# Two transformer layers with attention and routed experts on one core

A Trainium2 kernel in raw Bass, and a series of changes to it. Each change is traced through the code, then its result is given.

The program is unrolled by Python loops into one instruction stream per engine; `Eng.did` adds one to the engine's semaphore per marked instruction, `Arrivals` adds 16 per DMA, and `need` makes an engine wait for such marks. The first layer computes differential attention over eight batches of 512 tokens, then sends rows to chosen experts through indirect DMAs. The second layer walks 256 units of batch, head pair and query block: `scores1` multiplies on the tensor engine into `pS` and applies Exp, `normalise` scales on Pool, `turn` transposes, and `values` multiplies with `v1` into `bank[2]`. `project1`, `route1`, `gate` and `down` finish that layer and add into `x`, which is then stored. The large buffers `ar1` and `ar2` are reused by successive phases, with marks such as `hid_done`, `p_free`, `q_free` and `z_free` guarding the reuse.

## The inputs

The reference program's inputs, by name, type and shape:

~~~text
L0_attn_x: float32 [8, 512, 128]
L0_attn_Wq: float32 [128, 128]
L0_attn_bq: float32 [128]
L0_attn_Wk: float32 [128, 128]
L0_attn_bk: float32 [128]
L0_attn_Wv: float32 [128, 128]
L0_attn_bv: float32 [128]
L0_attn_Wp: float32 [128, 128]
L0_attn_bp: float32 [128]
L0_attn_lambda_q1: float32 [8, 1, 8]
L0_attn_lambda_k1: float32 [8, 1, 8]
L0_attn_lambda_q2: float32 [8, 1, 8]
L0_attn_lambda_k2: float32 [8, 1, 8]
L0_ffn_router_weight: float32 [8, 128]
L0_ffn_ff_pre_act_weight: float32 [8, 512, 128]
L0_ffn_gate_weight: float32 [8, 512, 128]
L0_ffn_ff_post_act_weight: float32 [8, 128, 512]
L1_attn_W_K: float32 [16, 64, 128]
L1_attn_W_Q: float32 [16, 64, 128]
L1_attn_W_V: float32 [16, 64, 128]
L1_attn_W_O: float32 [128, 1024]
L1_ffn_router_w: float32 [128, 8]
L1_ffn_router_bias: float32 []
L1_ffn_gate_w: float32 [8, 128, 64]
L1_ffn_up_w: float32 [8, 128, 64]
L1_ffn_down_w: float32 [8, 64, 128]
L1_ffn_s_gate_w: float32 [128, 256]
L1_ffn_s_up_w: float32 [128, 256]
L1_ffn_s_down_w: float32 [256, 128]
~~~

## The kernel

This version passes the check below. Parts that the changes do not touch are left out, as marked.

~~~python
from itertools import chain
import numpy as np
import concourse.bass as bass
from concourse import mybir
from concourse.alu_op_type import AluOpType as ALU
F32 = mybir.dt.float32
BF16 = mybir.dt.bfloat16
I32 = mybir.dt.int32
U32 = mybir.dt.uint32
ACT = mybir.ActivationFunctionType
AX = mybir.AxisListType
NB = 8
NT = 32
E = 8
CAP = 1280
LIST = 4096
CH = 256
NCH = 39
ROWS = NCH * CH
EPS = 1.1920929e-07
LN_EPS = 1e-5
NEG = -1e10
class Eng:
    def __init__(self, nc, eng, name):
        self.e = eng
        self.sem = nc.alloc_semaphore("done_" + name)
        self.n = 0
        self.seen = {}
    def did(self, ins):
        self.n += 1
        ins.then_inc(self.sem, 1)
        return (self.sem, self.n)
    def need(self, *marks):
        for m in marks:
            if m is None:
                continue
            sem, val = m
            key = sem.name if hasattr(sem, "name") else id(sem)
            if self.seen.get(key, 0) < val:
                self.e.wait_ge(sem, val)
                self.seen[key] = val
class Arrivals:
    def __init__(self, nc, name):
        self.sem = nc.alloc_semaphore(name)
        self.n = 0
    def add(self, ins):
        self.n += 16
        ins.then_inc(self.sem, 16)
        return (self.sem, self.n)
def program(nc, T, out):
    pe, dve, act, pool, sp = (Eng(nc, e, n) for e, n in (
        (nc.tensor, "pe"), (nc.vector, "dve"), (nc.scalar, "act"), (nc.gpsimd, "pool"), (nc.sync, "sp")))
    V, S, G, M = nc.vector, nc.scalar, nc.gpsimd, nc.tensor
    def sb(name, shape, dt=F32):
        return nc.alloc_sbuf_tensor(name, shape, dt)
    def dram(name, shape, dt=F32):
        return nc.dram_tensor(name, shape, dt, kind="Internal").ap()
    x = sb("x", [128, NT, 128])
    identf = sb("identf", [128, 128])
    identb = sb("identb", [128, 128], BF16)
    onesf = sb("onesf", [128, 128])
    ustrict = sb("ustrict", [128, 128])
    maskb = sb("maskb", [128, 128], BF16)
    mhalf = sb("mhalf", [128, 32])
    w0 = sb("w0", [128, 4, 128])
    bqk = sb("bqk", [128, 2])
    bvp = sb("bvp", [128, 2, 128])
    lam = sb("lam", [8, 4, 8])
    lamw = sb("lamw", [8, 32])
    nlv = sb("nlv", [128, 1])
    ar1 = sb("ar1", [128, 16384])
    ar2 = sb("ar2", [128, 8192])
    xn = sb("xn", [128, 4, 128])
    xnT = [sb(f"xnT{i}", [128, 512]) for i in range(2)]
    ln_sets = [[sb(f"ln_{n}{i}", [128, *d]) for n, d in (("st", (4, 6)), ("mv", (4, 2)), ("ve", (4,)), ("rs", (4,)))]
               for i in range(2)]
    bank = [nc.alloc_psum_tensor(f"bank{i}", [128, 512], F32) for i in range(4)]
    pS = [nc.alloc_psum_tensor(f"pS{i}", [128, 1024], F32) for i in range(2)]
    misc = bank[3]
    misc_free = [None]
    xin = T["x"].rearrange("(t p) d -> p t d", p=128)
    ax = [Arrivals(nc, f"ax{b}") for b in range(NB)]
    aw = Arrivals(nc, "aw")
    for b in range(1):
        t_x0 = ax[b].add(nc.sync.dma_start(x[:, 4 * b:4 * b + 4, :], xin[:, 4 * b:4 * b + 4, :]))
    got_x = [t_x0]
    for dst, src in ((w0, "W0"), (bqk, "bqk"), (bvp, "bvp"), (lam, "lam")):
        got_w = aw.add(nc.sync.dma_start(dst[tuple(slice(None) for _ in dst.shape)], T[src]))
    for b in range(1, NB):
        got_x.append(ax[b].add(nc.sync.dma_start(x[:, 4 * b:4 * b + 4, :], xin[:, 4 * b:4 * b + 4, :])))
    c0 = pool.did(G.memset(identf[:, :], 0.0))
    c1 = pool.did(G.memset(identb[:, :], 0.0))
    c2 = pool.did(G.memset(onesf[:, :], 1.0))
    c3 = pool.did(G.memset(mhalf[:, :], -0.5))
    pool.need(c0)
    G_id = pool.did(G.affine_select(out=identf[:, :], in_=identf[:, :], compare_op=ALU.not_equal, fill=1.0,
                                    base=0, pattern=[[-1, 128]], channel_multiplier=1))
    pool.need(c1)
    G_idb = pool.did(G.affine_select(out=identb[:, :], in_=identb[:, :], compare_op=ALU.not_equal, fill=1.0,
                                     base=0, pattern=[[-1, 128]], channel_multiplier=1))
    rt0 = sb("rt0", [128, E])
# ... lines 102 to 115 left out
    kw_ = [sb(f"kw{n}", [128, NT]) for n in range(2)]
    sidx = [sb(f"sidx{n}", [128, NT], U32) for n in range(2)]
    idx = [sb(f"idx{n}", [128, NT], U32) for n in range(2)]
    widx, ridx = sb("widx", [128, NCH], U32), sb("ridx", [128, 2 * NCH], U32)
    segm = sb("segm", [128, 256])
    xs = [sb(f"xs{i}", [128, 4, 128]) for i in range(2)]
    xsT = sb("xsT", [128, 512])
    zrow = sb("zrow", [128, 512])
    wv1, wo1 = sb("wv1", [128, 1024]), sb("wo1", [128, 8, 128])
    gw1, uw1, dw1 = sb("gw1", [128, 768]), sb("uw1", [128, 768]), sb("dw1", [128, 6, 128])
    rt1, rb1 = sb("rt1", [128, E]), sb("rb1", [128, 1])
    nm1, den1, rd1 = (sb(n, [128, 8]) for n in ("nm1", "den1", "rd1"))
    xT4 = sb("xT4", [128, 4096])
    wq1 = xT4[0:64, 0:2048].rearrange("p (h d) -> p h d", h=16)
    wk1 = xT4[0:64, 2048:4096].rearrange("p (h d) -> p h d", h=16)
    a_wl1 = Arrivals(nc, "a_wl1")
    for t_, n in ((wv1, "wv1"), (wo1, "wo1"), (gw1, "gw1"), (uw1, "uw1"), (dw1, "dw1"), (rt1, "rt1"), (rb1, "rb1")):
        got_w1 = a_wl1.add(nc.sync.dma_start(t_[tuple(slice(None) for _ in t_.shape)], T[n]))
    a_wqk = Arrivals(nc, "a_wqk")
    for t_, n in ((wq1, "wq1"), (wk1, "wk1")):
        got_wqk = a_wqk.add(nc.sync.dma_start(t_, T[n]))
    k = pool.did(G.memset(maskb[:, :], 0.0))
    pool.need(k)
    c_mask = pool.did(G.affine_select(out=maskb[:, :], in_=maskb[:, :], compare_op=ALU.is_ge, fill=NEG,
                                      base=0, pattern=[[-1, 128]], channel_multiplier=1))
    rows_in = dram("rows_in", [E * LIST, 128])
    rows_out = dram("rows_out", [ROWS + 1, 128])
    pool.need(c2)
    c_us = pool.did(G.affine_select(out=ustrict[:, :], in_=onesf[:, :], compare_op=ALU.is_gt, fill=0.0,
                                    base=0, pattern=[[1, 128]], channel_multiplier=-1))
    k_zero = pool.did(G.memset(zrow[:, :], 0.0))
    act.need(k_zero)
    k_zrow = Arrivals(nc, "a_zr").add(nc.scalar.dma_start(rows_out[ROWS:ROWS + 1, :], zrow[0:1, 0:128]))
    k = dve.did(V.memset(segm[:, :], 1.0))
    dve.need(k)
    c_seg = dve.did(V.memset(segm[:, 0:256:NT], 0.0))
    c_seg = dve.did(V.memset(rsum[:, 0, :], 0.0))
    xn_free = [None]
    def ln_stats(b, ready, i=0):
        stt, mv, ve, rstd = ln_sets[i]
        dve.need(ready)
        for t in range(4):
            k = dve.did(V.bn_stats(stt[:, t, :], x[:, 4 * b + t, :]))
        dve.need(k)
        for t in range(4):
            k = dve.did(V.bn_aggr(mv[:, t, :], stt[:, t, :]))
        dve.need(k)
        k = dve.did(V.tensor_scalar(ve[:, :], mv[:, :, 1], LN_EPS, None, ALU.add))
        pool.need(k, c3)
        return pool.did(G.tensor_tensor(rstd[:, :], ve[:, :], mhalf[:, 0:4], ALU.pow))
    def ln_apply(b, k_rstd, dst, free, i=0):
        mv, rstd = ln_sets[i][1], ln_sets[i][3]
        dve.need(k_rstd, free)
        for t in range(4):
            k = dve.did(V.tensor_scalar(dst[:, t, :], x[:, 4 * b + t, :], mv[:, t, 0:1], rstd[:, t:t + 1],
                                        ALU.subtract, ALU.mult))
        return k
    def transpose_tiles(srcs, ready):
        pe.need(ready, misc_free[0], G_id)
        for t, s in enumerate(srcs):
            ins = M.transpose(misc[:, 128 * t:128 * t + 128], s, identf[:, :])
        return pe.did(ins)
    ab = ar1[:, :].bitcast(BF16).rearrange("p (r s h n) -> p r s h n", r=2, s=2, h=16)
    qst = [ab[:, i, 0] for i in range(2)]
    kst = [ab[:, i, 1] for i in range(2)]
    vst = [ar2[:, 2048 * i:2048 * i + 2048].rearrange("p (k h c) -> p k h c", k=4, h=16) for i in range(2)]
    NPT = 8
    pt = [ar2[:, 4096 + 512 * i:4096 + 512 * i + 512] for i in range(NPT)]
    qkp = [sb(f"qkp{i}", [128, 3, 512], BF16) for i in range(2)]
    res = sb("res", [128, 512])
# ... lines 186 to 198 left out
    one_pair = float(np.frombuffer(np.uint32(0x3F803F80).tobytes(), np.float32)[0])
    flat = ar1[:, :].rearrange("p (r s f) -> p r s f", r=2, s=2)
    z_stack, z_v = [], []
    for i in range(2):
# ... lines 203 to 207 left out
        z_stack.append((a, b_, c))
        v0 = dve.did(V.memset(ar2[:, 2048 * i:2048 * i + 2048], 0.0))
        dve.need(v0)
        z_v.append(dve.did(V.memset(vst[i][:, :, :, 8:9], 1.0)))
# ... lines 212 to 215 left out
    dve.need(k)
    k = dve.did(V.tensor_reduce(lamw[:, 16:18], lamw[:, 0:16].rearrange("p (a d) -> p a d", a=2), AX.X, ALU.add))
    dve.need(k)
    k = dve.did(V.tensor_scalar(lamw[:, 18:20], lamw[:, 16:18], 5.0, None, ALU.min))
    act.need(k)
    k = act.did(S.activation(lamw[:, 20:22], lamw[:, 18:20], ACT.Exp))
    dve.need(k)
    k = dve.did(V.tensor_tensor(lamw[:, 22:23], lamw[:, 20:21], lamw[:, 21:22], ALU.subtract))
    dve.need(k)
    k = dve.did(V.tensor_scalar(lamw[:, 23:24], lamw[:, 22:23], 0.8, -1.0 / 8, ALU.add, ALU.mult))
    pe.need(k, c2)
    k = pe.did(M.matmul(misc[:, 0:1], onesf[0:8, :], lamw[:, 23:24], start=True, stop=True))
    dve.need(k)
    k_nlv = dve.did(V.tensor_copy(nlv[:, :], misc[:, 0:1]))
    misc_free[0] = k_nlv
    st = {"xnT_free": [None, None], "qkp_free": [None, None], "res_free": None, "v_ready": [None] * NB,
          "stack_ready": [None] * NB, "st_done": [None] * NB, "s_done": [None] * NB, "pv_done": [None] * NB,
          "x_done": [None] * NB}
    def prep(b):
        i = b % 2
# ... lines 236 to 249 left out
        for n in range(2):
            pe.need(k_T, misc_free[0], got_w)
            k = pe.did(M.matmul(misc[:, :], w0[:, n, :], xnT[i][:, :], start=True, stop=True))
            act.need(k, st["qkp_free"][n])
            k1 = act.did(S.activation(qkp[n][:, 0, :], misc[:, :], ACT.Identity, bias=bqk[:, n:n + 1]))
            dve.need(k1, st["res_free"])
            k2 = dve.did(V.scalar_tensor_tensor(res[:, :], misc[:, :], bqk[:, n:n + 1], qkp[n][:, 0, :],
# ... lines 257 to 263 left out
            if n == 0:
                sp.need(k1, k4, st["dq_free"][i] if "dq_free" in st else None)
                for a in range(3):
                    w = a_dq[i].add(nc.sync.dma_start(dq[i][:, 8 * a:8 * a + 8, :], qkp[0][:, a, :]))
                st["qkp_free"][0] = w
                yield
                sp.need(w, *z_stack[i], st["st_done"][b - 2] if b >= 2 else None)
                for g in range(3):
                    w = a_qs[i].add(nc.sync.dma_start(qst[i][24 * g:24 * g + 24, :, :],
                                                      dq[i].rearrange("h c n -> c h n")))
                k_qs = w
            else:
                sp.need(k1, k4)
                for a in range(5):
# ... lines 278 to 287 left out
        for t in range(4):
            ins = M.matmul(misc[:, 128 * t:128 * t + 128], xnT[i][:, 128 * t:128 * t + 128], w0[:, 2, :],
                           start=True, stop=True)
        k = pe.did(ins)
        st["xnT_free"][i] = k
        dve.need(k, z_v[i], st["pv_done"][b - 2] if b >= 2 else None)
        k = dve.did(V.tensor_tensor(vst[i][:, :, :, 0:8],
                                    misc[:, :].rearrange("p (t h d) -> p t h d", t=4, h=16),
# ... lines 296 to 304 left out
    def scores(Gr, j, halves=(0, 1)):
        b, g = Gr // 4, Gr % 4
        h = 4 * g + j
        for half in halves:
# ... lines 309 to 311 left out
            for q in range(2):
                qb = 2 * half + q
                ins = M.matmul(pS[s][:, 512 * q:512 * q + 512], qst[b % 2][0:96, h, 128 * qb:128 * qb + 128],
                               kst[b % 2][0:96, h, :], start=True, stop=True)
            k = pe.did(ins)
            dve.need(k, mx_free[Gr % 2])
            c = 4 * j + 2 * half
            pS_free[s] = dve.did(V.tensor_reduce(mx[Gr % 2][:, c:c + 2],
                                                 pS[s][:, :].rearrange("p (a n) -> p a n", a=2),
                                                 AX.X, ALU.max, negate=True))
        mx_ready[Gr] = pS_free[s]
        if g == 3 and j == 3:
            st["s_done"][b] = k
    mp_free, mT_free, m_ready = [None, None], [None, None], {}
    def shift_parts(Gr):
        i = Gr % 2
        mv_ = mx[i][:, :].rearrange("p (j q) -> p q j", j=4)
        dve.need(mx_ready[Gr], mp_free[i])
        k = dve.did(V.tensor_copy(mp[i][:, :, 0:4], mv_))
        dve.need(k)
        k = dve.did(V.tensor_tensor(mr[:, :, :], mv_, mp[i][:, :, 0:4], ALU.subtract))
        mx_free[i] = k
        dve.need(k)
        k = dve.did(V.tensor_copy(mp[i][:, :, 4:8], mr[:, :, :]))
        dve.need(k)
        return dve.did(V.tensor_tensor(mp[i][:, :, 8:12], mr[:, :, :], mp[i][:, :, 4:8], ALU.subtract))
    def shift_rows(Gr, ready):
# ... lines 339 to 341 left out
        for q in range(4):
            ins = M.transpose(mb[0:12, 128 * q:128 * q + 128], mp[i][:, q, :], identb[:, :])
        k = pe.did(ins)
        mp_free[i] = k
# ... lines 346 to 350 left out
        mT_free[i] = w
        sp.need(w, st["st_done"][b - 2] if b >= 2 else None)
        m_ready[Gr] = a_ms[i].add(nc.sync.dma_start(qst[b % 2][96:99, 4 * g:4 * g + 4, :],
                                                    dm[i].rearrange("(a j) n -> a j n", a=3)))
# ... lines 355 to 360 left out
    def st_exp(Gr, kb, j):
# ... lines 362 to 367 left out
        k = pe.did(M.matmul(bST[s][:, :], kst[b % 2][0:99, h, 128 * kb:128 * kb + 128], qst[b % 2][0:99, h, :],
                            start=True, stop=True))
        if (g, kb, j) == (3, 3, 3):
            st["st_done"][b] = k
        act.need(k, pt_free[p])
        bST_free[s] = act.did(S.activation(pt[p], bST[s][:, :], ACT.Exp, scale=8 ** -0.5))
        pt_ready[(Gr, kb, j)] = (p, bST_free[s])
    def pv(Gr, kb, j):
        b, g = Gr // 4, Gr % 4
        p, ready = pt_ready.pop((Gr, kb, j))
        pe.need(st["v_ready"][b], bO_free[0], ready)
        k = pt_free[p] = pe.did(M.matmul(bO[32 * j:32 * j + 32, :], vst[b % 2][:, kb, 4 * g + j, :], pt[p],
                                         start=(kb == 0), stop=(kb == 3)))
        if (kb, j) == (3, 3):
            if g == 3:
                st["pv_done"][b] = k
            st["o_done"] = k
    oT_free = [None]
    att_free = [None, None]
    def take_values():
        act.need(st["o_done"], oT_free[0])
        bO_free[0] = act.did(S.copy(oT[:, :], bO[:, :]))
# ... lines 390 to 431 left out
    def clear(b, half):
        sp.need(k_zero)
        rows = rows_in.rearrange("(e n) d -> e n d", e=E)[4 * half:4 * half + 4, 512 * b:512 * b + 512, :]
        k_clear[b] = a_zero[b].add(nc.sync.dma_start(rows.rearrange("e (p r) d -> p e (r d)", p=128),
                                                     zrow[:, None, :].broadcast_to([128, 4, 512])))
    sc_done, xsT_free = [None] * NB, [None]
    k_sel = [None] * NB
    def over(a, b):
        return a[:, 4 * b:4 * b + 4, None].broadcast_to([128, 4, E])
    def logits(b, ready, xT, w):
        B = slice(4 * b, 4 * b + 4)
# ... lines 443 to 453 left out
    def likely(b, ready):
        B = slice(4 * b, 4 * b + 4)
        yield
        dve.need(ready)
        k = dve.did(V.tensor_reduce(r32[1][:, B], rd[:, B, :], AX.X, ALU.add))
        dve.need(k)
        k = dve.did(V.reciprocal(r32[2][:, B], r32[1][:, B]))
        dve.need(k)
        k = dve.did(V.tensor_tensor(rp[:, B, :], rd[:, B, :], over(r32[2], b), ALU.mult))
        dve.need(k)
    def flat(a, b):
        return a[:, 4 * b:4 * b + 4, :].rearrange("p t e -> p (t e)")
    def chosen(b, pr, K):
        B = slice(4 * b, 4 * b + 4)
# ... lines 468 to 539 left out
    NG = 4 * NB
# ... lines 541 to 659 left out
    def twice(a):
        return a[:, :, None].broadcast_to(pair)
# ... lines 662 to 664 left out
    dve.need(k, k2)
    k2 = dve.did(V.tensor_tensor(loc2, loc2, twice(t_n), ALU.min))
    dve.need(k2)
    k_ri = dve.did(V.scalar_tensor_tensor(ridx[:, :].rearrange("p (c j) -> p c j", j=2), twice(t_e), float(LIST), loc2,
                                          ALU.mult, ALU.add))
    NWS = 4
    wx = [ar2[:, 1536 * i:1536 * i + 1536].rearrange("p (m f) -> p m f", m=3) for i in range(NWS)]
    xe = [ar1[:, 256 * i:256 * i + 256].rearrange("p (t d) -> p t d", d=128) for i in range(NWS)]
    xeT = [ar1[:, 1024 + 256 * i:1280 + 256 * i] for i in range(2)]
    hT = [[ar1[:, 2048 + 1024 * i + 256 * f:2304 + 1024 * i + 256 * f] for f in range(4)] for i in range(2)]
    sg = [ar1[:, 4096 + 256 * i:4352 + 256 * i] for i in range(4)]
    eo = [ar1[:, 5120 + 256 * i:5376 + 256 * i] for i in range(2)]
    a_wx, a_xe = ([Arrivals(nc, f"a_{n}{i}") for i in range(NWS)] for n in ("wx", "xe"))
    a_eo = [Arrivals(nc, f"a_eo{i}") for i in range(2)]
# ... lines 679 to 681 left out
    def fetch_rows(n):
        i = n % NWS
        pool.need(k_ri, sc_done[NB - 1], sc_done[NB - 2], xe_free.get(n - NWS), st["st_done"][NB - 1])
        for j in range(2):
            xe_ready[n] = a_xe[i].add(G.indirect_dma_start(
                xe[i][:, j, :], None, rows_in,
                bass.IndirectOffsetOnAxis(ap=ridx[:, 2 * n + j:2 * n + j + 1], axis=0)))
    def fetch_weights(n):
        i = n % NWS
        pool.need(k_wi, wx_free.get(n - NWS), st["pv_done"][NB - 1])
        wx_ready[n] = a_wx[i].add(G.indirect_dma_start(
            ar2[:, 1536 * i:1536 * i + 1536], None, wx_rows,
            bass.IndirectOffsetOnAxis(ap=widx[:, n:n + 1], axis=0)))
    def turn_rows(n):
        pe.need(xe_ready[n], row_free[0])
        for t in range(2):
            ins = M.transpose(row_bank[:, 128 * t:128 * t + 128], xe[n % NWS][:, t, :], identf[:, :])
        k = xe_free[n] = pe.did(ins)
        act.need(k, xeT_free.get(n - 2))
        row_free[0] = xeT_ready[n] = act.did(S.copy(xeT[n % 2], row_bank[:, 0:CH]))
# ... lines 702 to 706 left out
    def hidden(n, f):
        W = wx[n % NWS]
        pe.need(wx_ready[n], xeT_ready[n], pg_free[f])
        r = xeT[n % 2]
        M.matmul(pg[f][:, 0:CH], W[:, 0, 128 * f:128 * f + 128], r, start=True, stop=True)
        k = pe.did(M.matmul(pg[f][:, CH:2 * CH], W[:, 1, 128 * f:128 * f + 128], r, start=True, stop=True))
        act.need(k, sg_free[f])
        k2 = act.did(S.activation(sg[f], pg[f][:, CH:2 * CH], ACT.Silu))
# ... lines 715 to 719 left out
    def outward(n):
        i = n % 2
        W = wx[n % NWS][:, 2, :].rearrange("p (f d) -> p f d", f=4)
        pe.need(hT_ready[n], po_free[i])
        for t in range(2):
            for f in range(4):
                ins = M.matmul(po[i][:, 128 * t:128 * t + 128], hT[i][f][:, 128 * t:128 * t + 128], W[:, f, :],
                               start=(f == 0), stop=(f == 3))
        k = hT_free[i] = wx_free[n] = st["hid_done"] = pe.did(ins)
        dve.need(k, eo_free[i])
        k2 = po_free[i] = dve.did(V.tensor_copy(eo[i], po[i][:, 0:CH]))
# ... lines 731 to 734 left out
    def every(a):
        return a[:, :, None].broadcast_to([128, E, NT])
    def by_expert(a):
        return a.rearrange("p t e -> p e t")
    def by_tile(a):
        return a.rearrange("p e t -> p t e")
    def capacity():
        every_t = [128, NT, E]
        k = dve.did(V.tensor_tensor(rd, rp, rsel, ALU.mult))
        dve.need(k)
        k = dve.did(V.tensor_reduce(r32[0][:, :], rd, AX.X, ALU.add))
        dve.need(k)
        k = dve.did(V.tensor_scalar(r32[1][:, :], r32[0][:, :], EPS, None, ALU.max))
        dve.need(k)
        k = dve.did(V.reciprocal(r32[2][:, :], r32[1][:, :]))
# ... lines 750 to 756 left out
        def count(ready):
            dve.need(ready)
            return dve.did(V.tensor_reduce(cnt, eg, AX.X, ALU.add))
        def spread(ready):
            pe.need(ready, misc_free[0])
            return pe.did(M.matmul(misc[:, 0:8], onesf[:, :], cnt, start=True, stop=True))
        for bit in range(29, -1, -1):
            dve.need(k, k_tau)
            k = dve.did(V.tensor_scalar(cand.bitcast(I32), tau.bitcast(I32), 1 << bit, None, ALU.bitwise_or))
            dve.need(k)
            k = count(dve.did(V.tensor_tensor(eg, ewm, every(cand), ALU.is_ge)))
            yield
            k = spread(k)
            yield
            dve.need(k)
            k = misc_free[0] = dve.did(V.scalar_tensor_tensor(hit, misc[:, 0:8], CAP - 0.5, cand, ALU.is_ge, ALU.mult))
            dve.need(k)
            k_tau = dve.did(V.tensor_tensor(tau, tau, hit, ALU.max))
        dve.need(k_tau)
        k = dve.did(V.tensor_tensor(eg, ewm, every(tau), ALU.is_gt))
# ... lines 777 to 784 left out
        pe.need(kq, misc_free[0])
        M.matmul(misc[:, 0:256], ustrict[:, :], af, start=True, stop=True)
        k = pe.did(M.matmul(misc[:, 256:512], onesf[:, :], af, start=True, stop=True))
        dve.need(k, c_seg)
        k = dve.did(V.tensor_tensor_scan(escan, segm[:, :], misc[:, 256:512], 0.0, ALU.mult, ALU.add))
# ... lines 790 to 808 left out
        for n in range(2):
# ... lines 810 to 814 left out
            dve.need(k1)
            k1 = dve.did(V.tensor_reduce(r32[0][:, :], rd, AX.X, ALU.add))
            dve.need(k2)
            k2 = dve.did(V.tensor_reduce(kw_[n][:, :], rq, AX.X, ALU.add))
            dve.need(k1, k2)
            k = dve.did(V.tensor_scalar(idx[n][:, :], r32[0][:, :], float(ROWS), None, ALU.add))
# ... lines 821 to 824 left out
        dve.need(k, k1)
        k1 = dve.did(V.tensor_scalar(r32[1][:, :], r32[0][:, :], EPS, None, ALU.max))
        dve.need(k1)
        k1 = dve.did(V.reciprocal(r32[2][:, :], r32[1][:, :]))
# ... lines 829 to 859 left out
    for _ in cap:
        pass
    k_idx, k_w = kept["idx"], kept["w"]
    NGR = 8
    gat = [[ar2[:, 6144 + 256 * i + 128 * n:6272 + 256 * i + 128 * n] for n in range(2)] for i in range(NGR)]
    a_ga = [Arrivals(nc, f"a_ga{i}") for i in range(NGR)]
    gat_free = [st["pv_done"][NB - 1]] * NGR
    pool.need(*eo_free, k_zrow, k_idx)
    def fetch(b, t):
        i = (4 * b + t) % NGR
        pool.need(gat_free[i])
        for n in range(2):
            w = a_ga[i].add(G.indirect_dma_start(
                gat[i][n], None, rows_out, bass.IndirectOffsetOnAxis(ap=idx[n][:, 4 * b + t:4 * b + t + 1], axis=0)))
            yield w
    def combine(b, t, w):
        i, c = (4 * b + t) % NGR, 4 * b + t
        dve.need(w, k_w)
        k = dve.did(V.scalar_tensor_tensor(x[:, c, :], gat[i][0], kw_[0][:, c:c + 1], x[:, c, :], ALU.mult, ALU.add))
        dve.need(k)
        gat_free[i] = st["x_done"][b] = dve.did(V.scalar_tensor_tensor(
            x[:, c, :], gat[i][1], kw_[1][:, c:c + 1], x[:, c, :], ALU.mult, ALU.add))
    def returned(b):
        ws = []
        for t in range(4):
            for w in fetch(b, t):
                yield
            ws.append(w)
        for t in range(4):
            combine(b, t, ws[t])
            yield
    for _ in returned(0):
        pass
    zT = ar2[:, 0:4096].rearrange("p (r n) -> p r n", r=8)
    v1 = [ar1[:, 4096 * i:4096 * i + 4096].rearrange("p (k f) -> p k f", k=4) for i in range(2)]
    yT = [[ar1[:, 8192 + 1024 * i + 512 * a:8704 + 1024 * i + 512 * a] for a in range(2)] for i in range(2)]
    NP, NQ = 8, 4
    pr_ = [ar1[:, 10240 + 512 * i:10752 + 512 * i] for i in range(NP)]
    pT = [ar1[:, 14336 + 512 * i:14848 + 512 * i] for i in range(NQ)]
    old1 = [hT_free[0], hT_free[1], *eo_free]
    bank2_free = [row_free[0]]
    xT1 = xnT
    xT1_free, v1_free = [st["xnT_free"][0], st["xnT_free"][1]], [None, None]
    xT1_ready, v1_ready = {}, {}
    st["x_done1"] = [None] * NB
    def turn_batch(b, dst, free):
        k = ln_stats(b, st["x_done"][b])
        yield
        k = ln_apply(b, k, xn, xn_free[0])
        yield
        k = transpose_tiles([xn[:, t, :] for t in range(4)], k)
        xn_free[0] = k
        act.need(k, free)
        misc_free[0] = k = act.did(S.copy(dst, misc[:, :]))
        return k
    def prep1(b):
        i = b % 2
        xT1_ready[b] = k = yield from turn_batch(b, xT1[i][:, :], xT1_free[i])
        yield
        for t in range(4):
            for n in range(2):
                pe.need(k, misc_free[0], got_w1)
                k1 = pe.did(M.matmul(misc[:, :], xT1[i][:, 128 * t:128 * t + 128], wv1[:, 512 * n:512 * n + 512],
                                     start=True, stop=True))
                e_ = act if n else dve
                e_.need(k1, v1_free[i], *old1)
                o = v1[i][:, t, 512 * n:512 * n + 512]
                misc_free[0] = e_.did(S.copy(o, misc[:, :]) if n else V.tensor_copy(o, misc[:, :]))
                v1_ready.setdefault(b, []).append(misc_free[0])
                yield
    y_ready, y_free = {}, [None, None]
    def heads(b, r, a):
        i = (8 * b + r) % 2
        pe.need(xT1_ready[b], misc_free[0], k_mh)
        k = pe.did(M.matmul(misc[:, :], mh[r // 2][:, 128 * (2 * (r % 2) + a):128 * (2 * (r % 2) + a) + 128], xT1[b % 2][:, :], start=True, stop=True))
        dve.need(k, y_free[i], *old1)
        misc_free[0] = y_ready[(b, r, a)] = dve.did(V.tensor_copy(yT[i][a], misc[:, :]))
    e_ready, p_ready, p_free, q_ready, q_free = {}, {}, [None] * NP, {}, [None] * NQ
    s1_free = [[pg_free[0], pg_free[1]], [pg_free[2], pg_free[3]]]
    tt_free = [po_free[0], po_free[1]]
    o1_free = [bank2_free[0]]
    nm_free, rd_free = [None] * 8, [None] * 8
    def scores1(u, b, r, qb, a):
        s, w = u % 2, 128 * (qb + 1)
        i = (8 * b + r) % 2
        pe.need(y_ready[(b, r, a)], s1_free[s][a], *([st["hid_done"]] if u < 2 else []), c_mask)
        o = pS[s][:, 512 * a:512 * a + w]
        M.matmul(o, yT[i][a][:, 128 * qb:128 * qb + 128], xT1[b % 2][:, 0:w], start=True, stop=False)
        k = pe.did(M.matmul(o[:, w - 128:w], identb[:, :], maskb[:, :], start=False, stop=True))
        if qb == 3 and a == 1:
            y_free[i] = k
            if r == 7:
                xT1_free[b % 2] = k
        c = 2 * (u % 4) + a
        pi = (2 * u + a) % NP
        dve.need(k, nm_free[c])
        k = dve.did(V.tensor_reduce(nm1[:, c:c + 1], o, AX.X, ALU.max, negate=True))
        act.need(k, p_free[pi], rd_free[c])
        k = act.did(S.activation(pr_[pi][:, 0:w], o, ACT.Exp, bias=nm1[:, c:c + 1], accum_out=den1[:, c:c + 1]))
        s1_free[s][a] = nm_free[c] = e_ready[(u, a)] = k
    def normalise(u, qb):
        w, c = 128 * (qb + 1), 2 * (u % 4)
        dve.need(e_ready.pop((u, 0)), e_ready.pop((u, 1)), *[p_ready.get((u - 4, a)) for a in range(2)])
        k = dve.did(V.reciprocal(rd1[:, c:c + 2], den1[:, c:c + 2]))
        rd_free[c] = rd_free[c + 1] = k
        pool.need(k)
        for a in range(2):
            p = pr_[(2 * u + a) % NP][:, 0:w]
            p_ready[(u, a)] = pool.did(G.tensor_scalar(p, p, rd1[:, c + a:c + a + 1], 1.0, ALU.mult, ALU.mult))
    tbank = [bank[0], bank[1]]
    def turn(u, qb, a):
        w = 128 * (qb + 1)
        pi, qi = (2 * u + a) % NP, (2 * u + a) % NQ
        pe.need(p_ready[(u, a)], tt_free[a])
        for t in range(qb + 1):
            ins = M.transpose(tbank[a][:, 128 * t:128 * t + 128], pr_[pi][:, 128 * t:128 * t + 128], identf[:, :])
        k = p_free[pi] = pe.did(ins)
        e_ = dve if a else act
        e_.need(k, q_free[qi])
        o = pT[qi][:, 0:w]
        tt_free[a] = q_ready[(u, a)] = e_.did(V.tensor_copy(o, tbank[a][:, 0:w]) if a
                                              else S.copy(o, tbank[a][:, 0:w]))
    z_free = [None]
    def values(u, b, r, qb):
        pe.need(q_ready.pop((u, 0)), q_ready.pop((u, 1)), *v1_ready[b])
        if qb == 0:
            pe.need(o1_free[0])
        for t in range(qb + 1):
            for a in range(2):
                h = 2 * r + a
                ins = M.matmul(bank[2][64 * a:64 * a + 64, 128 * qb:128 * qb + 128], v1[b % 2][:, t, 64 * h:64 * h + 64],
                               pT[(2 * u + a) % NQ][:, 128 * t:128 * t + 128], start=(t == 0), stop=(t == qb))
        k = pe.did(ins)
        for a in range(2):
            q_free[(2 * u + a) % NQ] = k
        if qb == 3:
            act.need(k, z_free[0], k_wqk)
            o1_free[0] = act.did(S.copy(zT[:, r, :], bank[2][:, :]))
            if r == 7:
                v1_free[b % 2] = k
    def project1(b):
        ready = o1_free[0]
        for t in range(4):
            pe.need(ready, misc_free[0], got_w1)
            for r in range(8):
                ins = M.matmul(misc[:, 0:128], zT[:, r, 128 * t:128 * t + 128], wo1[:, r, :],
                               start=(r == 0), stop=(r == 7))
            k = z_free[0] = pe.did(ins)
            dve.need(k)
            xt = x[:, 4 * b + t, :]
            misc_free[0] = st["x_done1"][b] = dve.did(V.tensor_tensor(xt, misc[:, 0:128], xt, ALU.add))
            yield
    xT4_done, k_w1 = [None] * NB, [None] * NB
    def route1(b):
        B = slice(4 * b, 4 * b + 4)
        dst = xT4[:, 512 * b:512 * b + 512]
        k = ln_stats(b, st["x_done1"][b], 1)
        yield
        k = ln_apply(b, k, xs[0], xs_free[0], 1)
        yield
        k = xs_free[0] = transpose_tiles([xs[0][:, t, :] for t in range(4)], k)
        act.need(k)
        k = xT4_done[b] = misc_free[0] = act.did(S.copy(dst, misc[:, :]))
        yield
        yield from likely(b, logits(b, k, dst, rt1)[1])
        dve.need(got_w1)
        k = dve.did(V.tensor_scalar(rd[:, B, :], rp[:, B, :], rb1[:, 0:1], None, ALU.add))
        dve.need(k)
        k = yield from chosen(b, rd, 4)
        yield
        dve.need(k)
        k = dve.did(V.tensor_tensor(rq[:, B, :], rp[:, B, :], rsel[:, B, :], ALU.mult))
        dve.need(k)
        k = dve.did(V.tensor_reduce(r32[0][:, B], rq[:, B, :], AX.X, ALU.add))
        dve.need(k)
        k = dve.did(V.tensor_scalar(r32[1][:, B], r32[0][:, B], 1e-20, None, ALU.add))
        dve.need(k)
        k = dve.did(V.reciprocal(r32[2][:, B], r32[1][:, B]))
        dve.need(k)
        k_w1[b] = dve.did(V.tensor_tensor(rw[:, B, :], rq[:, B, :], over(r32[2], b), ALU.mult))
        yield
    xs_free = [sc_done[NB - 2]]
    work = prep1(0)
    for _ in range(3):
        next(work)
    for a in range(2):
        heads(0, 0, a)
    units = [(b, r, qb) for b in range(NB) for r in range(8) for qb in range(4)]
    NU = len(units)
    proj, back = iter(()), iter(())
    LN_, LT, LV = 1, 3, 4
    for u in range(NU + LV):
        if u < NU:
            b, r, qb = units[u]
            if r == 0 and qb == 0 and b + 1 < NB:
                back = returned(b + 1)
            scores1(u, b, r, qb, 0)
        if 0 <= u - LT < NU:
            turn(u - LT, units[u - LT][2], 0)
        if u < NU:
            if r == 2 and qb == 2 and b + 1 < NB:
                work = prep1(b + 1)
            next(back, None)
            if qb in (0, 3) or b == r == 0:
                next(work, None)
                if b == r == 0:
                    next(work, None)
            if qb in (0, 3):
                pass
            else:
                if r < 7:
                    heads(b, r + 1, qb - 1)
                elif b + 1 < NB:
                    for _ in work:
                        pass
                    heads(b + 1, 0, qb - 1)
            scores1(u, b, r, qb, 1)
        if 0 <= u - LN_ < NU:
            normalise(u - LN_, units[u - LN_][2])
        if 0 <= u - LT < NU:
            turn(u - LT, units[u - LT][2], 1)
        if 0 <= u - LV < NU:
            values(u - LV, *units[u - LV])
            if units[u - LV][1:] == (7, 3):
                proj = chain(proj, project1(units[u - LV][0]), route1(units[u - LV][0]))
        next(proj, None)
    s1_free = [s1_free[0][1], s1_free[1][1]]
    sr = [ar1[:, 768 * i:768 * i + 768] for i in range(2)]
    aa = [ar1[:, 2048 + 768 * i:2816 + 768 * i] for i in range(2)]
    aaT = [ar1[:, 4096 + 768 * i:4864 + 768 * i].rearrange("p (c n) -> p c n", c=6) for i in range(2)]
    g_free = [s1_free[0], s1_free[1]]
    h_free = [tt_free[0], tt_free[1]]
    sr_free, aa_free, aT4_free = [None, None], [None, None], [None, None]
    aa_ready, aT4_ready = {}, {}
    tr_free = [o1_free[0]]
    ar1_free = v1_free + [q_free[n] for n in range(NQ)]
    def gate(t):
        i = t % 2
        xt = xT4[:, 128 * t:128 * t + 128]
        pe.need(xT4_done[t // 4], g_free[i], h_free[i], s1_free[i])
        M.matmul(pS[i][:, 0:512], xt, gw1[:, 0:512], start=True, stop=True)
        k1 = pe.did(M.matmul(pS[i][:, 512:1024], xt, uw1[:, 0:512], start=True, stop=True))
        M.matmul(bank[i][:, 0:256], xt, gw1[:, 512:768], start=True, stop=True)
        k2 = pe.did(M.matmul(bank[i][:, 256:512], xt, uw1[:, 512:768], start=True, stop=True))
        act.need(k1, sr_free[i], *ar1_free)
        k1 = act.did(S.activation(sr[i][:, 0:512], pS[i][:, 0:512], ACT.Silu))
# ... lines 1106 to 1133 left out
    def down(t):
        i = t % 2
        pe.need(*aT4_ready.pop(t), misc_free[0])
        for c in range(6):
            ins = M.matmul(misc[:, 256:384], aaT[i][:, c, :], dw1[:, c, :], start=(c == 0), stop=(c == 5))
        k = aT4_free[i] = pe.did(ins)
        dve.need(k)
        misc_free[0] = k = dve.did(V.tensor_tensor(x[:, t, :], misc[:, 256:384], x[:, t, :], ALU.add))
        if t % 4 == 3:
            b = t // 4
            sp.need(k)
            done.append(a_out[b].add(nc.sync.dma_start(oview[:, 4 * b:4 * b + 4, :], x[:, 4 * b:4 * b + 4, :])))
    oview = out.rearrange("(t p) d -> p t d", p=128)
    a_out = [Arrivals(nc, f"a_out{b}") for b in range(NB)]
    done = []
    for t in range(NT + 2):
# ... lines 1150 to 1156 left out
        if t == 26:
            for _ in proj:
                pass
    sp.need(*done)
def layout(inputs):
# ... lines 1162 to 1184 left out
    def row(v):
        return np.broadcast_to(np.asarray(v, np.float32)[None], (128, len(v)))
    r["cst"] = c(np.concatenate([row(np.arange(NCH)), 128 * row(np.arange(2 * NCH)) + p, row(CH * np.arange(16)), p,
                                 row(LIST * np.arange(E)), row(np.tile([0] + [1] * 7, 4))], axis=1))
    return r
def kernel(**inputs):
    from concourse import bacc
    from concourse.bass_utils import run_bass_kernel_spmd
    arrays = layout(inputs)
    nc = bacc.Bacc("TRN2", target_bir_lowering=False, num_devices=1)
    T = {n: nc.dram_tensor("in_" + n, a.shape, mybir.dt.from_np(a.dtype), kind="ExternalInput").ap()
         for n, a in arrays.items()}
    out = nc.dram_tensor("out", (4096, 128), F32, kind="ExternalOutput").ap()
    program(nc, T, out)
    r = run_bass_kernel_spmd(nc, [{"in_" + n: a for n, a in arrays.items()}], core_ids=[0])
    return r.results[0]["out"].reshape(8, 512, 128)
~~~

## The check

Each version is built for the chip and then run in the instruction-level simulator with its race detector on. The run must end, and the outputs must be finite and agree with the reference within bounds. A version can fail by a data race (a PSUM bank conflict among them), a semaphore race, a deadlock, NaN or inf, wrong values, a read of memory that it has not written, or a refusal by the build. The simulator fills memory that was never written with NaN and refuses most reads of bytes that still belong to an earlier tile.

## Change 1, to the kernel above

~~~diff
--- before.py
+++ after.py
@@ -60,7 +60,7 @@
     identb = sb("identb", [128, 128], BF16)
     onesf = sb("onesf", [128, 128])
     ustrict = sb("ustrict", [128, 128])
-    maskb = sb("maskb", [128, 128], BF16)
+    maskf = sb("maskf", [128, 512])
     mhalf = sb("mhalf", [128, 32])
     w0 = sb("w0", [128, 4, 128])
     bqk = sb("bqk", [128, 2])
@@ -134,9 +134,9 @@
     a_wqk = Arrivals(nc, "a_wqk")
     for t_, n in ((wq1, "wq1"), (wk1, "wk1")):
         got_wqk = a_wqk.add(nc.sync.dma_start(t_, T[n]))
-    k = pool.did(G.memset(maskb[:, :], 0.0))
+    k = pool.did(G.memset(maskf[:, :], 0.0))
     pool.need(k)
-    c_mask = pool.did(G.affine_select(out=maskb[:, :], in_=maskb[:, :], compare_op=ALU.is_ge, fill=NEG,
+    c_mask = pool.did(G.affine_select(out=maskf[:, 384:512], in_=maskf[:, 384:512], compare_op=ALU.is_ge, fill=NEG,
                                       base=0, pattern=[[-1, 128]], channel_multiplier=1))
     rows_in = dram("rows_in", [E * LIST, 128])
     rows_out = dram("rows_out", [ROWS + 1, 128])
@@ -893,9 +893,11 @@
     zT = ar2[:, 0:4096].rearrange("p (r n) -> p r n", r=8)
     v1 = [ar1[:, 4096 * i:4096 * i + 4096].rearrange("p (k f) -> p k f", k=4) for i in range(2)]
     yT = [[ar1[:, 8192 + 1024 * i + 512 * a:8704 + 1024 * i + 512 * a] for a in range(2)] for i in range(2)]
-    NP, NQ = 8, 4
-    pr_ = [ar1[:, 10240 + 512 * i:10752 + 512 * i] for i in range(NP)]
-    pT = [ar1[:, 14336 + 512 * i:14848 + 512 * i] for i in range(NQ)]
+    NP, NQ = 10, 6
+    ORD = (0, 1, 2, 3)
+    ring = [ar1[:, 10240 + 512 * i:10752 + 512 * i] for i in range(12)] + [ar2[:, 4096 + 512 * i:4608 + 512 * i]
+                                                                          for i in range(4)]
+    pr_, pT = ring[:NP], ring[NP:NP + NQ]
     old1 = [hT_free[0], hT_free[1], *eo_free]
     bank2_free = [row_free[0]]
     xT1 = xnT
@@ -942,21 +944,22 @@
     def scores1(u, b, r, qb, a):
         s, w = u % 2, 128 * (qb + 1)
         i = (8 * b + r) % 2
-        pe.need(y_ready[(b, r, a)], s1_free[s][a], *([st["hid_done"]] if u < 2 else []), c_mask)
+        pe.need(y_ready[(b, r, a)], s1_free[s][a], *([st["hid_done"]] if u < 2 else []))
         o = pS[s][:, 512 * a:512 * a + w]
-        M.matmul(o, yT[i][a][:, 128 * qb:128 * qb + 128], xT1[b % 2][:, 0:w], start=True, stop=False)
-        k = pe.did(M.matmul(o[:, w - 128:w], identb[:, :], maskb[:, :], start=False, stop=True))
-        if qb == 3 and a == 1:
+        k = pe.did(M.matmul(o, yT[i][a][:, 128 * qb:128 * qb + 128], xT1[b % 2][:, 0:w], start=True, stop=True))
+        if qb == ORD[3] and a == 1:
             y_free[i] = k
             if r == 7:
                 xT1_free[b % 2] = k
         c = 2 * (u % 4) + a
         pi = (2 * u + a) % NP
-        dve.need(k, nm_free[c])
-        k = dve.did(V.tensor_reduce(nm1[:, c:c + 1], o, AX.X, ALU.max, negate=True))
-        act.need(k, p_free[pi], rd_free[c])
-        k = act.did(S.activation(pr_[pi][:, 0:w], o, ACT.Exp, bias=nm1[:, c:c + 1], accum_out=den1[:, c:c + 1]))
-        s1_free[s][a] = nm_free[c] = e_ready[(u, a)] = k
+        p = pr_[pi][:, 0:w]
+        dve.need(k, nm_free[c], p_free[pi], c_mask)
+        k = s1_free[s][a] = dve.did(V.tensor_tensor_reduce(p, o, maskf[:, 512 - w:512], -1.0, 3e38, ALU.add, ALU.min,
+                                                           accum_out=nm1[:, c:c + 1]))
+        act.need(k, rd_free[c])
+        nm_free[c] = e_ready[(u, a)] = act.did(S.activation(p, p, ACT.Exp, bias=nm1[:, c:c + 1], scale=-1.0,
+                                                            accum_out=den1[:, c:c + 1]))
     def normalise(u, qb):
         w, c = 128 * (qb + 1), 2 * (u % 4)
         dve.need(e_ready.pop((u, 0)), e_ready.pop((u, 1)), *[p_ready.get((u - 4, a)) for a in range(2)])
@@ -982,7 +985,7 @@
     z_free = [None]
     def values(u, b, r, qb):
         pe.need(q_ready.pop((u, 0)), q_ready.pop((u, 1)), *v1_ready[b])
-        if qb == 0:
+        if qb == ORD[0]:
             pe.need(o1_free[0])
         for t in range(qb + 1):
             for a in range(2):
@@ -992,7 +995,7 @@
         k = pe.did(ins)
         for a in range(2):
             q_free[(2 * u + a) % NQ] = k
-        if qb == 3:
+        if qb == ORD[3]:
             act.need(k, z_free[0], k_wqk)
             o1_free[0] = act.did(S.copy(zT[:, r, :], bank[2][:, :]))
             if r == 7:
@@ -1051,28 +1054,27 @@
     for u in range(NU + LV):
         if u < NU:
             b, r, qb = units[u]
-            if r == 0 and qb == 0 and b + 1 < NB:
+            n = u % 4
+            if r == 0 and n == 0 and b + 1 < NB:
                 back = returned(b + 1)
             scores1(u, b, r, qb, 0)
         if 0 <= u - LT < NU:
             turn(u - LT, units[u - LT][2], 0)
         if u < NU:
-            if r == 2 and qb == 2 and b + 1 < NB:
+            if r == 2 and n == 2 and b + 1 < NB:
                 work = prep1(b + 1)
             next(back, None)
-            if qb in (0, 3) or b == r == 0:
+            if n in (0, 3) or b == r == 0:
                 next(work, None)
                 if b == r == 0:
                     next(work, None)
-            if qb in (0, 3):
-                pass
-            else:
+            if n in (1, 2):
                 if r < 7:
-                    heads(b, r + 1, qb - 1)
+                    heads(b, r + 1, n - 1)
                 elif b + 1 < NB:
                     for _ in work:
                         pass
-                    heads(b + 1, 0, qb - 1)
+                    heads(b + 1, 0, n - 1)
             scores1(u, b, r, qb, 1)
         if 0 <= u - LN_ < NU:
             normalise(u - LN_, units[u - LN_][2])
@@ -1080,7 +1082,7 @@
             turn(u - LT, units[u - LT][2], 1)
         if 0 <= u - LV < NU:
             values(u - LV, *units[u - LV])
-            if units[u - LV][1:] == (7, 3):
+            if (u - LV) % 32 == 31:
                 proj = chain(proj, project1(units[u - LV][0]), route1(units[u - LV][0]))
         next(proj, None)
     s1_free = [s1_free[0][1], s1_free[1][1]]
~~~

The change moves the causal mask from a second matmul into a vector `tensor_tensor_reduce` with `maskf`, enlarges the `pr_` and `pT` rings, and keys the loop on `n`. Two things are to be checked: whether `p` and `nm1` hold the negated masked scores and their minimum, as Exp with `scale=-1.0` requires, and whether the `pT` slots in `ar2` are written only after the last read of `wx` there.

The DVE call adds `maskf[:, 512 - w:512]` to `o`, scales by -1.0 and reduces with `ALU.min` from 3e38: `p` is -(o + mask), and `nm1` is its row minimum. `maskf` is zero in columns 0 to 383 and triangular in 384 to 511, so every `w` puts the triangle on the last 128 keys. Exp forms exp(-p + nm1), which is 0 for masked keys. `dve.need(k, nm_free[c], p_free[pi], c_mask)` covers scores, mask and slot; ACT waits for the DVE mark, which as `s1_free` also ends the reads of `pS`.

`pT[2]` to `pT[5]` occupy `ar2` columns 4096 to 6143, inside `wx` slots 2 and 3, above `zT` and below `gat`. The last `wx` read is in `outward`, whose PE mark is `st["hid_done"]`; `scores1` waits for it when `u < 2`. `turn` starts at step 3, and its copy waits for a later PE mark `k`. A `pT` slot returns after three units, while `values` sets `q_free` one step after `turn`. All writes follow the reads.

Verdict: it passes the check.

Result: the version passed the check.

## Change 2, on top of change 1

~~~diff
--- before.py
+++ after.py
@@ -1047,10 +1047,10 @@
         next(work)
     for a in range(2):
         heads(0, 0, a)
-    units = [(b, r, qb) for b in range(NB) for r in range(8) for qb in range(4)]
+    units = [(b, r, qb) for b in range(NB) for r in range(8) for qb in ORD]
     NU = len(units)
     proj, back = iter(()), iter(())
-    LN_, LT, LV = 1, 3, 4
+    LN_, LT, LV = 1, 3, 5
     for u in range(NU + LV):
         if u < NU:
             b, r, qb = units[u]
~~~

The change draws the query-block order of `units` from `ORD` and raises `LV`, so that `values` runs five steps behind `scores1`. Two things are to be checked: whether every `pT` slot is read by `values` before `turn` writes it again, with `q_free` carrying that read, and whether `project1` has read all of `zT` under `z_free` before `values` of the next batch overwrites it.

`turn` for unit u runs in step u+3 and fills the two slots `(2 * u + a) % NQ`, with `NQ` equal to 6. The same indices return for unit u+3, whose `turn` runs in step u+6. `values` for unit u now runs in step u+5 and stores its PE mark in `q_free` for both slots. The copy in step u+6 therefore waits, through `e_.need(k, q_free[qi])`, for exactly that read. Three units fill the six slots, and no slot is needed twice.

`ORD` is `(0, 1, 2, 3)`, so batch b ends with unit 32b+31, which `values` reaches in step 32b+36. `project1` is chained there, and the `next(proj, None)` of steps 32b+36 to 32b+39 runs its four `t`, each updating `z_free[0]`. The next copy into `zT` comes from unit 32b+35, in step 32b+40, and `act.need(k, z_free[0], k_wqk)` names the fourth mark. Launch and overwrite both move with `LV`, and launches stay 32 steps apart, leaving 28 calls for `route1`, as many as in the passing version before.

Verdict: it passes the check.

Result: the version passed the check.

## Change 3, to the kernel above

~~~diff
--- before.py
+++ after.py
@@ -893,9 +893,11 @@
     zT = ar2[:, 0:4096].rearrange("p (r n) -> p r n", r=8)
     v1 = [ar1[:, 4096 * i:4096 * i + 4096].rearrange("p (k f) -> p k f", k=4) for i in range(2)]
     yT = [[ar1[:, 8192 + 1024 * i + 512 * a:8704 + 1024 * i + 512 * a] for a in range(2)] for i in range(2)]
-    NP, NQ = 8, 4
-    pr_ = [ar1[:, 10240 + 512 * i:10752 + 512 * i] for i in range(NP)]
-    pT = [ar1[:, 14336 + 512 * i:14848 + 512 * i] for i in range(NQ)]
+    NP, NQ = 10, 6
+    ORD = (0, 1, 2, 3)
+    ring = [ar1[:, 10240 + 512 * i:10752 + 512 * i] for i in range(12)] + [ar2[:, 4096 + 512 * i:4608 + 512 * i]
+                                                                          for i in range(4)]
+    pr_, pT = ring[:NP], ring[NP:NP + NQ]
     old1 = [hT_free[0], hT_free[1], *eo_free]
     bank2_free = [row_free[0]]
     xT1 = xnT
@@ -942,11 +944,10 @@
     def scores1(u, b, r, qb, a):
         s, w = u % 2, 128 * (qb + 1)
         i = (8 * b + r) % 2
-        pe.need(y_ready[(b, r, a)], s1_free[s][a], *([st["hid_done"]] if u < 2 else []), c_mask)
+        pe.need(y_ready[(b, r, a)], s1_free[s][a], *([st["hid_done"]] if u < 2 else []))
         o = pS[s][:, 512 * a:512 * a + w]
-        M.matmul(o, yT[i][a][:, 128 * qb:128 * qb + 128], xT1[b % 2][:, 0:w], start=True, stop=False)
-        k = pe.did(M.matmul(o[:, w - 128:w], identb[:, :], maskb[:, :], start=False, stop=True))
-        if qb == 3 and a == 1:
+        k = pe.did(M.matmul(o, yT[i][a][:, 128 * qb:128 * qb + 128], xT1[b % 2][:, 0:w], start=True, stop=True))
+        if qb == ORD[3] and a == 1:
             y_free[i] = k
             if r == 7:
                 xT1_free[b % 2] = k
~~~

The change places `pr_` and `pT` in a longer ring that extends into `ar2`, and makes `scores1` issue one matmul per half without the `identb`/`maskb` matmul or the `c_mask` wait. Two things are to be checked: whether the `pT` slots in `ar2` are disjoint from live `wx`, `zT` and `gat` data, and whether the scores reaching `tensor_reduce` and Exp carry the causal mask.

`ring` covers `ar1` columns 10240 to 16383 and `ar2` columns 4096 to 6143. `pr_` takes ten slots, so four of the six `pT` slots lie in `ar2`, above `zT` (0 to 4095) and below `gat` (6144 to 8191). They share bytes with `wx` slots 2 and 3, but `scores1` waits for `st["hid_done"]`, the last `outward` mark, when `u < 2`, and `turn` copies only after a later PE mark. This place holds.

`o` now receives one matmul with `start=True, stop=True` over keys 0 to w-1. The width `w = 128 * (qb + 1)` drops later blocks only; inside the last block, query p must not see keys j > p, which is 8128 of 16384 entries. `maskb` holds `NEG` for them, but nothing reads it any more. `tensor_reduce` takes its maximum over all of `o`, and Exp adds those keys to `pr_` and `den1`. `normalise` only scales, `turn` moves whole blocks, and `values` multiplies them all. Query 0 averages 128 values instead of one: finite numbers, but wrong ones.

Verdict: it gives wrong values.

Result: the version gave wrong values.

~~~text
output 0 (8, 512, 128): relative error 2.890e-01 (under 2e-2 is asked for); farthest at (0, 1, 36): -7.7945780754089355 for 19.10341453552246
~~~

## Change 4, on top of change 2

~~~diff
--- before.py
+++ after.py
@@ -953,13 +953,11 @@
                 xT1_free[b % 2] = k
         c = 2 * (u % 4) + a
         pi = (2 * u + a) % NP
-        p = pr_[pi][:, 0:w]
-        dve.need(k, nm_free[c], p_free[pi], c_mask)
-        k = s1_free[s][a] = dve.did(V.tensor_tensor_reduce(p, o, maskf[:, 512 - w:512], -1.0, 3e38, ALU.add, ALU.min,
-                                                           accum_out=nm1[:, c:c + 1]))
-        act.need(k, rd_free[c])
-        nm_free[c] = e_ready[(u, a)] = act.did(S.activation(p, p, ACT.Exp, bias=nm1[:, c:c + 1], scale=-1.0,
-                                                            accum_out=den1[:, c:c + 1]))
+        dve.need(k, nm_free[c])
+        k = dve.did(V.tensor_reduce(nm1[:, c:c + 1], o, AX.X, ALU.max, negate=True))
+        act.need(k, p_free[pi], rd_free[c])
+        k = act.did(S.activation(pr_[pi][:, 0:w], o, ACT.Exp, bias=nm1[:, c:c + 1], accum_out=den1[:, c:c + 1]))
+        s1_free[s][a] = nm_free[c] = e_ready[(u, a)] = k
     def normalise(u, qb):
         w, c = 128 * (qb + 1), 2 * (u % 4)
         dve.need(e_ready.pop((u, 0)), e_ready.pop((u, 1)), *[p_ready.get((u - 4, a)) for a in range(2)])
@@ -985,7 +983,7 @@
     z_free = [None]
     def values(u, b, r, qb):
         pe.need(q_ready.pop((u, 0)), q_ready.pop((u, 1)), *v1_ready[b])
-        if qb == ORD[0]:
+        if qb == 0:
             pe.need(o1_free[0])
         for t in range(qb + 1):
             for a in range(2):
~~~

The change replaces the `tensor_tensor_reduce` in `scores1` by a `tensor_reduce` maximum and an Exp that read the scores from `pS`, and tests `qb == 0` in `values`. Two things are to be checked: whether the causal mask is applied to the scores before the maximum and the Exp, and whether `s1_free` marks the last read of `pS` before the next matmul writes that half.

`scores1` fills `o` with a single matmul, `start=True, stop=True`, of `yT` and `xT1`, which adds no mask. In the version it starts from, `maskf` enters only as the second input of `tensor_tensor_reduce`. Here `V.tensor_reduce(nm1[:, c:c + 1], o, AX.X, ALU.max, negate=True)` and the Exp both read `o` itself. `maskf` is still filled by Pool, yet no instruction after the fill reads it, and the wait on `c_mask` is gone.

For query p of block qb, the keys 128·qb+p+1 to 128·qb+127 therefore keep their raw scores. They enter the maximum, `den1` and `pr_`. `normalise` multiplies by `rd1`, `turn` transposes every block, and `values` sums all of them, so nothing removes these keys later. The first query of a batch mixes 128 values where only its own is allowed.

At the second place, ACT waits for the DVE mark before Exp, and `s1_free[s][a]` is the Exp's mark, so it covers both reads of `pS` before unit u+2 writes that half. `ORD[0]` is 0, so the test in `values` is equal. The order is safe; the attention output is wrong.

Verdict: it gives wrong values.

Result: the version gave wrong values.

~~~text
output 0 (8, 512, 128): relative error 2.890e-01 (under 2e-2 is asked for); farthest at (0, 1, 36): -7.7945780754089355 for 19.103422164916992
~~~
